# A change to a kernel

A Trainium2 kernel in raw Bass. Each change is traced through the code before it is run; then its result is given, and at the end why.

## The inputs

The reference program's inputs, by name, type and shape:

~~~text
L0_attn_x: float32 [4, 512, 256]
L0_attn_pre_norm_w: float32 [256]
L0_attn_w_a: float32 [256, 256]
L0_attn_w_i: float32 [256, 256]
L0_attn_w_v: float32 [256, 256]
L0_attn_out_proj_w: float32 [256, 256]
L0_attn_decay_bias: float32 [256]
L0_attn_ffn_norm_w: float32 [256]
L0_attn_w_gate_up: float32 [256, 2048]
L0_attn_w_down: float32 [1024, 256]
L0_ffn_w_router: float32 [256, 8]
L0_ffn_w_fc: float32 [8, 256, 256]
L0_ffn_w_proj: float32 [8, 256, 256]
~~~

## The kernel

This version passes the check below. Parts that the changes do not touch are left out, as marked.

~~~python
import concourse.bass as bass
from concourse import mybir
from contextlib import ExitStack
ALU = mybir.AluOpType
ACT = mybir.ActivationFunctionType
F32 = mybir.dt.float32
F32R = mybir.dt.float32r
F16 = mybir.dt.float16
BF16 = mybir.dt.bfloat16
I32 = mybir.dt.int32
U32 = mybir.dt.uint32
AX = mybir.AxisListType
P = 128
SCAN = 64
LN_EPS = 1e-5
RMS_EPS = 1e-6
DECAY_MIN = 1e-10
GAIN_MIN = 1e-4
LOW = -3.0e38
KB = 1024
class Chain:
    def __init__(self, eng, sem):
        self.eng, self.sem, self.n = eng, sem, 0
    def step(self, ins):
        ins.then_inc(self.sem, 1)
        self.n += 1
        self.eng.wait_ge(self.sem, self.n)
def recurrent_moe_block(nc, x, pre_norm_w, w_a, w_i, w_v, out_proj_w, decay_bias, ffn_norm_w,
                        w_gate_up, w_down, w_router, w_fc, w_proj, out):
    B, S, D = x.shape
    E = w_router.shape[1]
    FF = w_down.shape[0]
    K = D // P
    J = S // P
    T = B * J
    M = FF // P
    TOP = 2
    XG = 4
    YB = 4
    N = T * P
    ROW = D + E
    NB = (TOP * T * P - E) // P + E
# ... lines 43 to 45 left out
    xh_dram = nc.dram_tensor("xh_dram", [N + P, ROW], F32, kind="Internal").ap()
    xh_t = xh_dram[0:N, 0:D].rearrange("(b j p) d -> b p j d", p=P, j=J)
    acc_dram = [nc.dram_tensor(f"acc{u}_dram", [N + P, D], F32, kind="Internal").ap() for u in range(2)]
    acc_t = [a[0:N].rearrange("(b j p) d -> b p j d", p=P, j=J) for a in acc_dram]
    with ExitStack() as ctx:
        def sem(name):
            return ctx.enter_context(nc.semaphore(name))
        ROOM = 212000
        arena = ctx.enter_context(nc.sbuf_tensor("arena", [P, ROOM // 4], F32))
        ORIGIN = nc.sbuf_base - ROOM
        top = [0]
        def room(size):
            at = top[0]
            top[0] = (at + size + 31) // 32 * 32
            assert top[0] <= ROOM, top[0]
            return at
        SIZE = {F32: 4, F32R: 4, F16: 2, BF16: 2, I32: 4, U32: 4}
        def put(name, shape, dt=F32, at=None):
            size = SIZE[dt]
            for n in shape[1:]:
                size *= n
            at = room(size) if at is None else at
            return nc.alloc_sbuf_tensor_at(name, shape, dt, offset=ORIGIN + at)
        pre_w, ffn_w, bias = put("pre_w", [P, K]), put("ffn_w", [P, K]), put("bias", [P, K])
        ident, ones = put("ident", [P, P]), put("ones", [P, P])
        before, ones_bf = put("before", [P, P], BF16), put("ones_bf", [P, P], BF16)
# ... lines 72 to 80 left out
        stats, mv = put("stats", [P, T, 6]), put("mv", [P, T, 2])
        tv, rn1, nb1, negm = put("tv", [P, T]), put("rn1", [P, T]), put("nb1", [P, T]), put("negm", [P, T])
        q, q2, qt = put("q", [P, T]), put("q2", [P, T]), put("qt", [P, T])
        prob = put("prob", [P, TOP, T])
# ... lines 85 to 90 left out
        def halves(name, shape, hi, lo):
            return put(name + "_hi", shape, F32R, hi), put(name + "_lo", shape, F32R, lo), put(name + "_raw", shape, F32, lo)
        Wgu = halves("Wgu", [P, K, 2 * FF], room(16 * KB), room(16 * KB))
        Wd = halves("Wd", [P, M, D], room(8 * KB), room(8 * KB))
        Wfc_hi_at, Wfc_lo_at = room(16 * KB), room(16 * KB)
        Wfc = halves("Wfc", [P, E, K, D], Wfc_hi_at, Wfc_lo_at)
        Wpj_hi_at, Wpj_lo_at = room(16 * KB), room(16 * KB)
        Wpj = halves("Wpj", [P, E, K, D], Wpj_hi_at, Wpj_lo_at)
        Waiv_at = Wpj_lo_at
        Waiv = halves("Waiv", [P, K, 3 * D], Waiv_at, Waiv_at + 6 * KB)
        Wo = put("Wo", [P, K, D])
        hT = [(put(f"hT{u}_hi", [P, K, S], F32R, at), put(f"hT{u}_lo", [P, K, S], F32R, at + 4 * KB))
              for u, at in enumerate((Wpj_hi_at, Wpj_hi_at + 8 * KB))]
        slot_at = [room(8 * KB) for _ in range(3)]
        dec = [put(f"dec{b}", [P, K, S], F32, slot_at[b % 3]) for b in range(B)]
        gi = [put(f"gi{b}", [P, K, S], F32, slot_at[b % 3] + 4 * KB) for b in range(B)]
        cum_at = room(4 * KB)
        cum = put("cum", [P, K, S], F32, cum_at)
        X = [put(f"X{b}", [P, J, D]) for b in range(B)]
        h2T_at = [room(8 * KB), slot_at[1]]
        h2T = [(put(f"h2T{u}_hi", [P, K, S], F32R, at), put(f"h2T{u}_lo", [P, K, S], F32R, at + 4 * KB))
               for u, at in enumerate(h2T_at)]
        gu_at = room(4 * KB)
        gu = [put(f"gu{u}", [P, S], F32, gu_at + 2 * KB * u) for u in range(2)]
        guT_at = room(8 * KB)
        gain = [put(f"gain{b}", [P, K, S], F32, at)
                for b, at in enumerate((cum_at, Wpj_hi_at, Wpj_hi_at + 4 * KB, cum_at))]
        guT = [(put(f"guT{u}_hi", [P, S], F32R, guT_at + 4 * KB * u),
                put(f"guT{u}_lo", [P, S], F32R, guT_at + 4 * KB * u + 2 * KB)) for u in range(2)]
        xhT = [put(f"xhT{u}", [P, K, S], F32, guT_at + 4 * KB * u) for u in range(2)]
        moe_at = room(20 * KB - 256)
        at_lane = put("at_lane", [P, TOP * T, P], F16, moe_at)
        zero = put("zero", [P, ROW], F32, moe_at)
        id_block = put("id_block", [P, TOP * T, NB + 1], F16, moe_at + 8 * KB)
        h2_first = put("h2_first", [P, J, D], F32, moe_at + 8 * KB + 2560)
        junk_first = put("junk_first", [P, J, D], BF16, moe_at + 8 * KB + 2560)
        over = [moe_at + 12 * KB + 2560]
        def small(name, shape, dt=F32):
            size = SIZE[dt]
            for n in shape[1:]:
                size *= n
            at = over[0]
            over[0] = (at + size + 31) // 32 * 32
            return put(name, shape, dt, at)
        logit, lg2, tmp = small("logit", [P, T, E]), small("lg2", [P, T, E]), small("tmp", [P, T, E])
        best, first = small("best", [P, TOP, T]), small("first", [P, TOP, T])
# ... lines 137 to 146 left out
        hi_f, lo_f = small("hi_f", [P, TOP * T]), small("lo_f", [P, TOP * T])
        assert over[0] <= moe_at + 20 * KB - 256
        over = [Wpj_lo_at + 12 * KB]
        at_block = small("at_block", [P, TOP * T, NB + 1], F16)
        past, expert_f = small("past", [P, NB + 1, E]), small("expert_f", [P, NB + 1])
        assert over[0] <= Wpj_lo_at + 16 * KB
        over = [moe_at]
        xg = [small(f"xg{u}", [P, ROW]) for u in range(XG)]
        xgT = [(small(f"xgT{u}_hi", [P, K, P], F32R), small(f"xgT{u}_lo", [P, K, P], F32R)) for u in range(2)]
        act_e = [small(f"act_e{u}", [P, D]) for u in range(2)]
        aT = [(small(f"aT{u}_hi", [P, K, P], F32R), small(f"aT{u}_lo", [P, K, P], F32R)) for u in range(2)]
        yb = [small(f"yb{u}", [P, D]) for u in range(YB)]
        assert over[0] <= moe_at + 20 * KB - 256
        h2 = [h2_first] + [put("h2", [P, J, D], F32, cum_at)] * (B - 1)
        junk = [junk_first] + [put("junk", [P, J, D], BF16, cum_at)] * (B - 1)
        ps = ctx.enter_context(nc.psum_tensor("ps", [P, 8, 512], F32))
        x_loaded = [sem(f"x_loaded{b}") for b in range(B)]
        small_loaded, router_loaded, wo_loaded = sem("small_loaded"), sem("router_loaded"), sem("wo_loaded")
        consts_ready = sem("consts_ready")
        w_hi, w_lo, we_lo = sem("w_hi"), sem("w_lo"), sem("we_lo")
        dve_chain, pool_chain = sem("dve_chain"), sem("pool_chain")
        var_ready, rstd_ready, xh_ready = sem("var_ready"), sem("rstd_ready"), sem("xh_ready")
        xh_stored = [sem(f"xh_stored{b}") for b in range(B)]
        xT_done, hT_hi, hT_split, xhT_copied = sem("xT_done"), sem("hT_hi"), sem("hT_split"), sem("xhT_copied")
        logit_done, logit_copied = sem("logit_done"), sem("logit_copied")
        q2_ready, q_ready = sem("q2_ready"), sem("q_ready")
        zero_row, zero_stored = sem("zero_row"), sem("zero_stored")
        x_copied = sem("x_copied")
        aiv_done, a_ready, ig_ready, iv_ready = sem("aiv_done"), sem("a_ready"), sem("ig_ready"), sem("iv_ready")
        square_ready, sqrt_ready, signal_ready, rec_ready = (sem("square_ready"), sem("sqrt_ready"),
                                                             sem("signal_ready"), sem("rec_ready"))
# ... lines 178 to 194 left out
        def rows(w):
            return w.rearrange("(k p) n -> p k n", p=P)
# ... lines 197 to 205 left out
        FFN_FIRST, FFN_ALL = 6, len(pieces)
# ... lines 207 to 210 left out
        ALL = len(pieces)
        UNDER_SCAN, UNDER_ROUTING = ALL - 4, ALL - 1
        w_loaded = [sem(f"w_loaded{n}") for n in range(ALL)]
        TX, LOGIT = 0, 7
        T1, T2, FC, PJ = 2, 3, 6, 7
        DOWN = 4
        def rec_bank(b, n):
            return 2 + (6 * b + n) % 5
        def rec_taken(b, n):
            return (a_ready, ig_ready, iv_ready)[n // 2], K * b + n % 2 + 1
        FIRST = 4
        LAST = 19
        PROJECT = {5: 1, 9: 2, 15: 3}
        TURN = {6: 1, 12: 2, 18: 3}
        def first_block(d):
            return sum((3 if e == LAST else 2) + (e in PROJECT) + (e in TURN) for e in range(FIRST, d))
        def blocks_of(d):
            return range(first_block(d), first_block(d) + (3 if d == LAST else 2))
        def block_after(d):
            return first_block(d) + 2
        assert blocks_of(LAST)[-1] == NB - 1
        def added(i):
            return y_added[i % 2], 16 * (i // 2 + 1)
        def gu_bank(d):
            if d < FIRST:
                return 2 * ((d + 1) % 2)
            return 0 if d <= LAST else 2 * ((d - LAST) % 2)
        def gu_bank_before(d):
            for e in range(d - 1, -1, -1):
                if gu_bank(e) == gu_bank(d):
                    return e
            return None
        PRODUCTS = ((0, 0), (0, 1), (1, 0))
        block = ctx.enter_context(nc.Block())
        @block.sync
        def _(sp):
            def load_x(b):
                sp.dma_start(X[b][:, :, :], x_t[b]).then_inc(x_loaded[b], 16)
            def load_piece(n):
                sp.dma_start(pieces[n][1][2], pieces[n][0]).then_inc(w_loaded[n], 16)
# ... lines 251 to 267 left out
            sp.dma_start(acc_dram[0][0:N], x.rearrange("b s d -> (b s) d")).then_inc(x_copied, 16)
            sp.wait_ge(aiv_done, 6 * B)
            for n in range(UNDER_SCAN, UNDER_ROUTING):
                load_piece(n)
# ... lines 272 to 286 left out
        def _(pe):
            def product(dst, lhs, rhs, start, stop, group=False):
                return nc.tensor.matmul(dst, lhs, rhs, start=start, stop=stop, skip_group_check=group)
            def keep_clock(n, bank):
                for _ in range(n):
                    nc.tensor.matmul(ps[:, bank, 0:P], ones_bf[:, :], before[:, :], start=True, stop=True)
            def transpose_tokens(src, bank, done):
                for k in range(K):
                    for j in range(J):
                        last = nc.tensor.transpose(ps[:, bank + k, j * P:(j + 1) * P],
                                                   src[:, j, k * P:(k + 1) * P], ident[:, :])
                last.then_inc(done, 1)
            def transpose_x(c):
                pe.wait_ge(xh_ready, c + 1)
                if c:
                    pe.wait_ge(xhT_copied, c)
                transpose_tokens(X[c], TX, xT_done)
            def logits(c):
                pe.wait_ge(xhT_copied, c + 1)
                if c == 0:
                    pe.wait_ge(router_loaded, 16)
                for j in range(J):
                    t = J * c + j
                    for k in range(K):
                        last = nc.tensor.matmul(ps[:, LOGIT, t * E:(t + 1) * E], xhT[c % 2][:, k, j * P:(j + 1) * P],
                                                Wr[:, k, :], start=k == 0, stop=k == K - 1)
                last.then_inc(logit_done, 1)
            def aiv(b, n):
                what, r = n // 2, n % 2
                if n == 0:
                    pe.wait_ge(hT_split, K * (b + 1))
                    if b == 0:
                        pe.wait_ge(w_lo, 3)
                p = 6 * b + n - 5
                if p >= 0:
                    pe.wait_ge(*rec_taken(p // 6, p % 6))
                col = what * D + r * P
                for m, (l, h) in enumerate(PRODUCTS):
                    for k in range(K):
                        last = product(ps[:, rec_bank(b, n), :], Waiv[l][:, k, col:col + P], hT[b % 2][h][:, k, :],
                                       m + k == 0, m == 2 and k == K - 1)
                last.then_inc(aiv_done, 1)
            def output_projection(b, side):
                if side == 0:
                    pe.wait_ge(rec_ready, K * (b + 1))
                    if b == 0:
                        pe.wait_ge(wo_loaded, 16)
                        pe.wait_ge(xhT_copied, B)
                    else:
                        pe.wait_ge(*[(gu_ready, d + 1) for d in PROJECT if PROJECT[d] == b][0])
                for j in (2 * side, 2 * side + 1):
                    for k in range(K):
                        last = nc.tensor.matmul(ps[:, side, (j % 2) * D:(j % 2 + 1) * D],
                                                dec[b][:, k, j * P:(j + 1) * P], Wo[:, k, :], start=k == 0, stop=k == K - 1)
                last.then_inc(o_done, 1)
            def transpose_h2(b, k):
                if k == 0:
                    pe.wait_ge(h2_ready, b + 1)
                    if b == 0:
                        pe.wait_ge(x1_done, J)
                    else:
                        pe.wait_ge(*[(gu_ready, d + 1) for d in TURN if TURN[d] == b][0])
                for j in range(J):
                    last = nc.tensor.transpose(ps[:, k, j * P:(j + 1) * P], h2[b][:, j, k * P:(k + 1) * P], ident[:, :])
                last.then_inc(h2T_done, 1)
            def count():
                pe.wait_ge(both_ready, 1)
                bothv = both[:, :, :].rearrange("p e t -> p (e t)")
                nc.tensor.matmul(ps[:, 7, 0:E * T], before[:, :], bothv, start=True, stop=True)
                nc.tensor.matmul(ps[:, 7, E * T:2 * E * T], ones_bf[:, :], bothv, start=True, stop=True).then_inc(count_done, 1)
            def slots():
                pe.wait_ge(a_ready, K * B)
                for k in range(TOP):
                    pe.wait_ge(block_ready, k + 1)
                    pe.wait_ge(lane_ready, 2 * k + 2)
                    for n in range(k * T, (k + 1) * T):
                        last = nc.tensor.matmul(ps[:, 6, 0:NB + 1], at_lane[:, n, :], id_block[:, n, :],
                                                start=n == 0, stop=n == TOP * T - 1)
                last.then_inc(slots_done, 1)
# ... lines 366 to 396 left out
            def down(d, js=range(J)):
# ... lines 398 to 404 left out
                for j in js:
                    for n, (l, h) in enumerate(PRODUCTS):
                        last = product(ps[:, DOWN + j // 2, (j % 2) * D:(j % 2 + 1) * D],
                                       guT[d % 2][l][:, j * P:(j + 1) * P], Wd[h][:, m, :],
                                       m == 0 and j % 2 == 0 and n == 0, m == M - 1 and n == 2, True)
                if js[-1] == J - 1:
                    last.then_inc(down_done, 1)
            pe.wait_ge(consts_ready, 1)
            keep_clock(56, 7)
            transpose_x(0)
            keep_clock(24, 7)
            for n in range(4):
                aiv(0, n)
            transpose_x(1)
            aiv(0, 4)
            aiv(0, 5)
            logits(0)
            aiv(1, 0)
            aiv(1, 1)
            transpose_x(2)
            for n in range(2, 4):
                aiv(1, n)
            logits(1)
            for n in range(4, 6):
                aiv(1, n)
            transpose_x(3)
            logits(2)
            output_projection(0, 0)
            output_projection(0, 1)
            logits(3)
            for n in range(4):
                aiv(2, n)
            count()
            transpose_h2(0, 0)
            transpose_h2(0, 1)
            aiv(2, 4)
            aiv(2, 5)
            for n in range(6):
                aiv(3, n)
            for d in range(FIRST):
                gate_up(d, 0)
                gate_up(d, 1)
                if d == 2:
                    slots()
                if d:
                    down(d - 1)
# ... lines 451 to 453 left out
            def load_experts(i):
                n = min(XG, NB - i)
                regs = sets[i // XG % 2][:n]
                pe.reg_load(regs, expert_u[0:1, i:i + n])
                for v, reg in enumerate(regs):
                    expert[i + v] = pe.snap(reg, min_val=0, max_val=E - 1)
            def block_transpose(bank, src, done):
                for k in range(K):
                    last = nc.tensor.transpose(ps[:, bank, k * P:(k + 1) * P], src[:, k * P:(k + 1) * P], ident[:, :])
                last.then_inc(done, 1)
            def layer(bank, lhs, w, v, done):
                for n, (l, h) in enumerate(PRODUCTS):
                    for k in range(K):
                        last = product(ps[:, bank, 0:D], lhs[l][:, k, :], w[h][:, v, k, :],
                                       n + k == 0, n == 2 and k == K - 1)
                last.then_inc(done, 1)
# ... lines 470 to 542 left out
        def _(act):
            A = nc.scalar
            def weights_hi(n):
                if n == UNDER_SCAN:
                    act.wait_ge(aiv_done, 6 * B)
                    act.wait_ge(signal_ready, K * 3)
                act.wait_ge(w_loaded[n], 16)
                A.activation(pieces[n][1][0], pieces[n][1][2], ACT.Copy).then_inc(w_hi, 1)
            def normalise_x(c):
                act.wait_ge(rstd_ready, c + 1)
                for j in range(J):
                    t = J * c + j
                    last = A.activation(X[c][:, j, :], X[c][:, j, :], ACT.Identity, scale=rn1[:, t:t + 1],
                                        bias=nb1[:, t:t + 1])
                last.then_inc(xh_ready, 1)
            def store_xh(c):
                act.wait_ge(xh_ready, c + 1)
                act.dma_start(xh_t[c], X[c][:, :, :]).then_inc(xh_stored[c], 16)
            def split_h(c):
                act.wait_ge(xT_done, c + 1)
                if c == 0:
                    act.wait_ge(small_loaded, 48)
                if c >= 2:
                    act.wait_ge(aiv_done, 6 * (c - 1))
                for k in range(K):
                    A.activation(hT[c % 2][0][:, k, :], ps[:, TX + k, :], ACT.Copy,
                                 scale=pre_w[:, k:k + 1]).then_inc(hT_hi, 1)
            def copy_xh(c):
                act.wait_ge(hT_split, K * (c + 1))
                if c >= 2:
                    act.wait_ge(logit_done, c - 1)
                A.activation(xhT[c % 2][:, :, :], ps[:, TX:TX + 2, :], ACT.Copy).then_inc(xhT_copied, 1)
            def decay(b, r):
                act.wait_ge(aiv_done, 6 * b + r + 1)
                if b == 3:
                    act.wait_ge(o_done, 2)
                A.activation(dec[b][:, r, :], ps[:, rec_bank(b, r), :], ACT.Sigmoid, bias=bias[:, r:r + 1]).then_inc(a_ready, 1)
            def input_gate(b, r):
                act.wait_ge(aiv_done, 6 * b + 3 + r)
                A.activation(gi[b][:, r, :], ps[:, rec_bank(b, 2 + r), :], ACT.Sigmoid).then_inc(ig_ready, 1)
            def decay_squares(b):
                for r in range(K):
                    act.wait_ge(a_ready, K * b + r + 1)
                    if b in (1, 2):
                        act.wait_ge(aiv_done, 6 * 3)
                    if b == 3:
                        act.wait_ge(rec_ready, r + 1)
                    A.activation(gain[b][:, r, :], dec[b][:, r, :], ACT.Square).then_inc(square_ready, 1)
            def gains(b):
                for r in range(K):
                    act.wait_ge(square_ready, K * b + r + 1)
                    A.activation(gain[b][:, r, :], gain[b][:, r, :], ACT.Sqrt, scale=-1.0,
                                 bias=one[:, 0:1]).then_inc(sqrt_ready, 1)
            def squares(b):
                for j in range(J):
                    act.wait_ge(x1_done, J * b + j + 1)
                    last = A.activation(junk[b][:, j, :], X[b][:, j, :], ACT.Square, accum_out=ssq[:, J * b + j:J * b + j + 1])
                last.then_inc(ssq_ready, 1)
            def normalise(b):
                act.wait_ge(rn2_ready, b + 1)
                for j in range(J):
                    last = A.activation(h2[b][:, j, :], X[b][:, j, :], ACT.Copy, scale=rn2[:, J * b + j:J * b + j + 1])
                last.then_inc(h2_ready, 1)
            def split_h2(b):
                if b >= 2:
                    act.wait_ge(u_done, M * (b - 1))
                for k in range(K):
                    act.wait_ge(h2T_done, K * b + k + 1)
                    A.activation(h2T[b % 2][0][:, k, :], ps[:, k, :], ACT.Copy,
                                 scale=ffn_w[:, k:k + 1]).then_inc(h2T_hi, 1)
            def probabilities():
                act.wait_ge(gap_ready, 1)
                for k, sign in enumerate((1.0, -1.0)):
                    A.activation(prob[:, k, :], gap[:, :], ACT.Sigmoid, scale=sign).then_inc(prob_ready, 1)
            def gate(d):
                act.wait_ge(g_done, d + 1)
                if d >= 2:
                    act.wait_ge(gu_split, d - 1)
                A.activation(gu[d % 2][:, :], ps[:, gu_bank(d), :], ACT.Sigmoid if d < 2 else ACT.Silu).then_inc(sg_ready, 1)
            def split_gu(d):
                act.wait_ge(gu_ready, d + 1)
                if d >= 2:
                    act.wait_ge(down_done, d - 1)
                if d < 2:
                    act.wait_ge(logit_done, B)
                A.activation(guT[d % 2][0][:, :], gu[d % 2][:, :], ACT.Copy).then_inc(gu_hi, 1)
            flat = "p k n -> p (k n)"
            def block_in(i):
                act.wait_ge(t1_done, i + 1)
                if i >= 2:
                    act.wait_ge(fc_done, i - 1)
                A.activation(xgT[i % 2][0][:, :, :].rearrange(flat), ps[:, T1, 0:D], ACT.Copy).then_inc(xg_hi, 1)
            def block_y(i):
                act.wait_ge(pj_done, i + 1)
                act.wait_ge(p_ready, i + 1)
                if i >= YB:
                    act.wait_ge(*added(i - YB))
                A.activation(yb[i % YB][:, :], ps[:, PJ, 0:D], ACT.Copy,
                             scale=p_slot[:, i % 4:i % 4 + 1]).then_inc(y_ready, 1)
            def block_middle(i):
                act.wait_ge(t2_done, i + 1)
                if i >= 2:
                    act.wait_ge(pj_done, i - 1)
                A.activation(aT[i % 2][0][:, :, :].rearrange(flat), ps[:, T2, 0:D], ACT.Copy).then_inc(a_hi, 1)
            def block_relu(i):
                act.wait_ge(fc_done, i + 1)
                if i >= 2:
                    act.wait_ge(t2_done, i - 1)
                A.activation(act_e[i % 2][:, :], ps[:, FC, 0:D], ACT.Relu).then_inc(relu_done, 1)
            act.wait_ge(consts_ready, 1)
            for dst, src in ((pre_w, pre_norm_w), (ffn_w, ffn_norm_w), (bias, decay_bias)):
                act.dma_start(dst[:, :], src.rearrange("(k p) -> p k", p=P),
                              allow_slow_non_contiguous=True).then_inc(small_loaded, 16)
            for n in range(3):
                weights_hi(n)
            normalise_x(0)
            store_xh(0)
            normalise_x(1)
            split_h(0)
            copy_xh(0)
            store_xh(1)
            decay(0, 0)
            decay(0, 1)
            normalise_x(2)
            input_gate(0, 0)
            input_gate(0, 1)
            split_h(1)
            decay_squares(0)
            gains(0)
            copy_xh(1)
            store_xh(2)
            normalise_x(3)
            decay(1, 0)
            decay(1, 1)
            split_h(2)
            copy_xh(2)
            store_xh(3)
            input_gate(1, 0)
            input_gate(1, 1)
            split_h(3)
            copy_xh(3)
            weights_hi(3)
            squares(0)
            weights_hi(4)
            normalise(0)
            decay(2, 0)
            decay(2, 1)
            weights_hi(5)
            input_gate(2, 0)
            input_gate(2, 1)
            split_h2(0)
            decay_squares(1)
            decay_squares(2)
            decay(3, 0)
            decay(3, 1)
            probabilities()
            weights_hi(6)
            input_gate(3, 0)
            input_gate(3, 1)
            weights_hi(7)
            gate(0)
            decay_squares(3)
            weights_hi(8)
            split_gu(0)
            gate(1)
# ... lines 708 to 755 left out
        def _(dve):
            chain = Chain(dve, dve_chain)
            V = nc.vector
            def statistics(c):
                dve.wait_ge(x_loaded[c], 16)
                for t in range(J * c, J * (c + 1)):
                    last = V.bn_stats(stats[:, t, :], X[c][:, t % J, :])
                chain.step(last)
                for t in range(J * c, J * (c + 1)):
                    last = V.bn_aggr(mv[:, t, :], stats[:, t, :])
                chain.step(last)
                V.tensor_scalar(negm[:, J * c:J * (c + 1)], mv[:, J * c:J * (c + 1), 0], -1.0, None, ALU.mult)
                V.tensor_scalar(tv[:, J * c:J * (c + 1)], mv[:, J * c:J * (c + 1), 1], 1.0 + RMS_EPS,
                                LN_EPS * RMS_EPS, ALU.mult, ALU.add).then_inc(var_ready, 1)
            def split_h(c):
                for k in range(K):
                    dve.wait_ge(hT_hi, K * c + k + 1)
                    V.scalar_tensor_tensor(out=hT[c % 2][1][:, k, :], in0=ps[:, TX + k, :], scalar=pre_w[:, k:k + 1],
                                           in1=hT[c % 2][0][:, k, :].bitcast(F32), op0=ALU.mult,
                                           op1=ALU.subtract).then_inc(hT_split, 1)
            def scales():
                chain.step(V.tensor_scalar(q2[:, :], mv[:, :, 1], LN_EPS, None, ALU.add))
                chain.step(V.reciprocal(qt[:, :], q2[:, :]))
                chain.step(V.tensor_tensor(qt[:, :], qt[:, :], mv[:, :, 1], ALU.mult))
                V.tensor_scalar(q2[:, :], qt[:, :], RMS_EPS, None, ALU.add).then_inc(q2_ready, 1)
            def gated_value(b, r):
                dve.wait_ge(ig_ready, K * b + r + 1)
                dve.wait_ge(aiv_done, 6 * b + 5 + r)
                V.tensor_tensor(gi[b][:, r, :], gi[b][:, r, :], ps[:, rec_bank(b, 4 + r), :], ALU.mult).then_inc(iv_ready, 1)
            def signal(b, r):
                dve.wait_ge(sqrt_ready, K * b + r + 1)
                dve.wait_ge(iv_ready, K * b + r + 1)
                V.scalar_tensor_tensor(out=gi[b][:, r, :], in0=gain[b][:, r, :], scalar=GAIN_MIN, in1=gi[b][:, r, :],
                                       op0=ALU.max, op1=ALU.mult).then_inc(signal_ready, 1)
            def cumulate(b, r):
                dve.wait_ge(square_ready, K * b + r + 1)
                dve.wait_ge(signal_ready, K * (3 if b == 1 else b) + r + 1)
                if b >= 2:
                    dve.wait_ge(h2T_done, K * b)
                chain.step(V.tensor_scalar(dec[b][:, r, :], dec[b][:, r, :], DECAY_MIN, None, ALU.max))
                chain.step(V.tensor_tensor_scan(cum[:, r, :], restart[:, :], dec[b][:, r, :], 0.0, ALU.max, ALU.mult))
            def recur(b, r):
                chain.step(V.scalar_tensor_tensor(out=gi[b][:, r, :], in0=cum[:, r, :], scalar=1.0, in1=gi[b][:, r, :],
                                                  op0=ALU.min, op1=ALU.mult))
                V.tensor_tensor_scan(dec[b][:, r, :], dec[b][:, r, :], gi[b][:, r, :], 0.0,
                                     ALU.mult, ALU.add).then_inc(rec_ready, 1)
            def add_residual(b, side):
                dve.wait_ge(q_ready, 1)
                dve.wait_ge(xh_stored[b], 16)
                dve.wait_ge(o_done, 2 * b + side + 1)
                for j in (2 * side, 2 * side + 1):
                    V.scalar_tensor_tensor(out=X[b][:, j, :], in0=X[b][:, j, :], scalar=q[:, J * b + j:J * b + j + 1],
                                           in1=ps[:, side, (j % 2) * D:(j % 2 + 1) * D],
                                           op0=ALU.mult, op1=ALU.add).then_inc(x1_done, 1)
            def split_h2(b):
                for k in range(K):
                    dve.wait_ge(h2T_hi, K * b + k + 1)
                    V.scalar_tensor_tensor(out=h2T[b % 2][1][:, k, :], in0=ps[:, k, :], scalar=ffn_w[:, k:k + 1],
                                           in1=h2T[b % 2][0][:, k, :].bitcast(F32), op0=ALU.mult,
                                           op1=ALU.subtract).then_inc(h2T_split, 1)
            def take_logits():
                dve.wait_ge(logit_done, B)
                ins = V.tensor_copy(logit[:, :, :], ps[:, LOGIT, 0:T * E].rearrange("p (t e) -> p t e", e=E))
                ins.then_inc(logit_copied, 1)
            def top_two():
                dve.wait_ge(logit_copied, 1)
                te = [P, T, E]
                rank_te = rank8[:, None, :].to_broadcast(te)
                work = logit
                for k in range(TOP):
                    chain.step(V.tensor_reduce(best[:, k, :], work[:, :, :], AX.X, ALU.max))
                    chain.step(V.tensor_tensor(tmp[:, :, :], work[:, :, :], best[:, k, :, None].to_broadcast(te),
                                               ALU.is_equal))
                    chain.step(V.tensor_tensor(tmp[:, :, :], tmp[:, :, :], rank_te, ALU.mult))
                    chain.step(V.tensor_reduce(first[:, k, :], tmp[:, :, :], AX.X, ALU.max))
                    chain.step(V.tensor_tensor(mask[:, k, :, :], rank_te, first[:, k, :, None].to_broadcast(te),
                                               ALU.is_equal))
                    if k == 0:
                        chain.step(V.scalar_tensor_tensor(out=lg2[:, :, :], in0=mask[:, 0, :, :], scalar=LOW,
                                                          in1=logit[:, :, :], op0=ALU.mult, op1=ALU.add))
                        work = lg2
                V.tensor_tensor(both[:, :, :].rearrange("p e t -> p t e"), mask[:, 0, :, :], mask[:, 1, :, :],
                                ALU.add).then_inc(both_ready, 1)
                dve.wait_ge(q_ready, 1)
                chain.step(V.tensor_tensor(gap[:, :], best[:, 0, :], best[:, 1, :], ALU.subtract))
                V.tensor_tensor(gap[:, :], gap[:, :], q[:, :], ALU.mult).then_inc(gap_ready, 1)
            def take_counts():
                dve.wait_ge(count_done, 1)
                flat = "p e t -> p (e t)"
                before_ps, count_ps = ps[:, 7, 0:E * T], ps[:, 7, E * T:2 * E * T]
                chain.step(V.tensor_tensor_scan(upto[:, :, :].rearrange(flat), ones[:, :], count_ps, 0.0,
                                                ALU.mult, ALU.add))
                chain.step(V.tensor_tensor(upto[:, :, :].rearrange(flat), upto[:, :, :].rearrange(flat), count_ps,
                                           ALU.subtract))
                V.tensor_tensor(slot[:, :, :].rearrange(flat), upto[:, :, :].rearrange(flat), before_ps, ALU.add)
                ins = V.tensor_reduce(cnt_e[:, :], count_ps.rearrange("p (e t) -> p e t", t=T), AX.X, ALU.add)
                ins.then_inc(count_taken, 1)
            def place_tokens():
                dve.wait_ge(count_taken, 1)
                chain.step(V.tensor_scalar(cnt_i[:, :], cnt_e[:, :], float(P - 1), None, ALU.add))
                chain.step(V.tensor_scalar(nblk_i[:, :], cnt_i[:, :], 7, None, ALU.logical_shift_right))
                chain.step(V.tensor_copy(nblk[:, :], nblk_i[:, :]))
                chain.step(V.tensor_tensor_scan(blk_end[:, :], ones[:, 0:E], nblk[:, :], 0.0, ALU.mult, ALU.add))
                chain.step(V.tensor_tensor(shift[:, :], blk_end[:, :], nblk[:, :], ALU.subtract))
                chain.step(V.scalar_tensor_tensor(out=shift[:, :], in0=shift[:, :], scalar=float(P),
                                                  in1=upto[:, :, 0], op0=ALU.mult, op1=ALU.subtract))
                chain.step(V.tensor_tensor(slot[:, :, :], slot[:, :, :], shift[:, :, None].to_broadcast([P, E, T]),
                                           ALU.add))
                for k in range(TOP):
                    last = V.tensor_tensor(picked[:, k, :, :], mask[:, k, :, :],
                                           slot[:, :, :].rearrange("p e t -> p t e"), ALU.mult)
                chain.step(last)
                chain.step(V.tensor_reduce(slot_f[:, :], picked[:, :, :, :].rearrange("p k t e -> p (k t) e"),
                                           AX.X, ALU.add))
                chain.step(V.tensor_copy(slot_i[:, :], slot_f[:, :]))
                V.tensor_scalar(hi_i[:, :], slot_i[:, :], 7, None, ALU.logical_shift_right)
                chain.step(V.tensor_scalar(lo_i[:, :], slot_i[:, :], P - 1, None, ALU.bitwise_and))
                V.tensor_copy(hi_f[:, :], hi_i[:, :])
                chain.step(V.tensor_copy(lo_f[:, :], lo_i[:, :]))
            def blocks(k):
                tb = [P, T, NB + 1]
                mine = slice(k * T, (k + 1) * T)
                chain.step(V.tensor_tensor(at_block[:, mine, :], lane16[:, None, 0:NB + 1].to_broadcast(tb),
                                           hi_f[:, mine, None].to_broadcast(tb), ALU.is_equal))
                V.tensor_tensor(id_block[:, mine, :], at_block[:, mine, :],
                                token[:, :, None].to_broadcast(tb), ALU.mult).then_inc(block_ready, 1)
            def lanes(part):
                if part == 0:
                    dve.wait_ge(zero_stored, 48)
                n = TOP * T // 4
                mine = slice(part * n, (part + 1) * n)
                V.tensor_tensor(at_lane[:, mine, :], lane16[:, None, :].to_broadcast([P, n, P]),
                                lo_f[:, mine, None].to_broadcast([P, n, P]), ALU.is_equal).then_inc(lane_ready, 1)
            def experts():
                be = [P, NB + 1, E]
                chain.step(V.tensor_tensor(past[:, :, :], blk_end[:, None, :].to_broadcast(be),
                                           lane[:, 0:NB + 1, None].to_broadcast(be), ALU.is_le))
                chain.step(V.tensor_reduce(expert_f[:, :], past[:, :, :], AX.X, ALU.add))
                V.tensor_scalar(expert_u[:, :], expert_f[:, :], float(E - 1), None, ALU.min)
                V.tensor_scalar(one_of[:, :, 0], past[:, :, 0], -1.0, 1.0, ALU.mult, ALU.add)
                V.tensor_tensor(one_of[:, :, 1:E], past[:, :, 0:E - 1], past[:, :, 1:E],
                                ALU.subtract).then_inc(experts_ready, 1)
            def token_weights():
                dve.wait_ge(prob_ready, TOP)
# ... lines 900 to 907 left out
            def block_list():
                dve.wait_ge(slots_done, 1)
                chain.step(V.tensor_scalar(row_of[:, :], ps[:, 6, 0:NB + 1], 0.0, lane_p[:, 0:1], ALU.is_equal,
                                           ALU.mult))
                V.scalar_tensor_tensor(out=gather_u[:, :], in0=ps[:, 6, 0:NB + 1], scalar=float(N), in1=row_of[:, :],
                                       op0=ALU.add, op1=ALU.add).then_inc(routed, 1)
            def weights_lo(n):
                dve.wait_ge(w_hi, n + 1)
                hi, lo, raw = pieces[n][1]
                V.tensor_tensor(lo, raw, hi.bitcast(F32), ALU.subtract).then_inc(we_lo, 1)
            def gate(d):
                dve.wait_ge(sg_ready, d + 1)
                chain.step(V.tensor_tensor(gu[d % 2][:, :], gu[d % 2][:, :], ps[:, gu_bank(d), :], ALU.mult))
            def up(d):
                if d >= 2:
                    dve.wait_ge(sg_ready, d + 1)
                dve.wait_ge(u_done, d + 1)
                V.tensor_tensor(gu[d % 2][:, :], gu[d % 2][:, :], ps[:, gu_bank(d) + 1, :],
                                ALU.mult).then_inc(gu_ready, 1)
            def split_gu(d):
                dve.wait_ge(gu_hi, d + 1)
                V.tensor_tensor(guT[d % 2][1][:, :], gu[d % 2][:, :], guT[d % 2][0][:, :].bitcast(F32),
                                ALU.subtract).then_inc(gu_split, 1)
            def take_down(b):
                dve.wait_ge(h2_ready, b + 1)
                dve.wait_ge(down_done, M * (b + 1))
                for side in range(2):
                    two = X[b][:, 2 * side:2 * side + 2, :].rearrange("p j d -> p (j d)")
                    last = V.tensor_tensor(two, two, ps[:, DOWN + side, :], ALU.add)
                last.then_inc(down_added, 1)
            def add_down(b):
                dve.wait_ge(acc_added[b], 32)
                dve.wait_ge(down_done, M * (b + 1))
                for side in range(2):
                    two = X[b][:, 2 * side:2 * side + 2, :].rearrange("p j d -> p (j d)")
                    V.tensor_tensor(two, two, ps[:, DOWN + side, :], ALU.add).then_inc(out_ready, 1)
            def block_weight(i):
                dve.wait_ge(t1_done, i + 1)
                if i >= 2:
                    dve.wait_ge(p_ready, i - 1)
                if i >= 4:
                    dve.wait_ge(y_ready, i - 3)
                V.scalar_tensor_tensor(out=picks[:, i % 2, :], in0=xg[i % XG][:, D:ROW], scalar=1.0,
                                       in1=one_of[:, i, :], op0=ALU.mult, op1=ALU.mult,
                                       accum_out=p_slot[:, i % 4:i % 4 + 1]).then_inc(p_ready, 1)
            flat = "p k n -> p (k n)"
            def block_in(i):
                dve.wait_ge(xg_hi, i + 1)
                V.tensor_tensor(xgT[i % 2][1][:, :, :].rearrange(flat), ps[:, T1, 0:D],
                                xgT[i % 2][0][:, :, :].rearrange(flat).bitcast(F32), ALU.subtract).then_inc(xg_split, 1)
            def block_square(i):
                dve.wait_ge(relu_done, i + 1)
                V.tensor_tensor(act_e[i % 2][:, :], ps[:, FC, 0:D], act_e[i % 2][:, :], ALU.mult).then_inc(act_ready, 1)
            def block_middle(i):
                dve.wait_ge(a_hi, i + 1)
                V.tensor_tensor(aT[i % 2][1][:, :, :].rearrange(flat), ps[:, T2, 0:D],
                                aT[i % 2][0][:, :, :].rearrange(flat).bitcast(F32), ALU.subtract).then_inc(a_split, 1)
            statistics(0)
            statistics(1)
            split_h(0)
            statistics(2)
            dve.wait_ge(consts_ready, 1)
            V.tensor_copy(lane16[:, :], lane_i[:, :])
            V.tensor_copy(token[:, :], token_i[:, :])
            chain.step(V.tensor_copy(lane[:, :], lane_i[:, :]))
            V.tensor_scalar(lane_p[:, :], token[:, 0:1], float(N), None, ALU.add)
            chain.step(V.tensor_scalar(rank8[:, :], lane[:, 0:E], -1.0, float(E), ALU.mult, ALU.add))
            statistics(3)
            split_h(1)
            gated_value(0, 0)
            gated_value(0, 1)
            scales()
            signal(0, 0)
            signal(0, 1)
            cumulate(0, 0)
            recur(0, 0)
            split_h(2)
            cumulate(0, 1)
            recur(0, 1)
            split_h(3)
            gated_value(1, 0)
            gated_value(1, 1)
            add_residual(0, 0)
            add_residual(0, 1)
            take_logits()
            top_two()
            take_counts()
            place_tokens()
            split_h2(0)
            gated_value(2, 0)
            gated_value(2, 1)
            blocks(0)
            blocks(1)
            gated_value(3, 0)
            gated_value(3, 1)
            lanes(0)
# ... lines 1004 to 1083 left out
        def _(pool):
            chain = Chain(pool, pool_chain)
            G = nc.gpsimd
# ... lines 1087 to 1103 left out
            def root_x(c):
                pool.wait_ge(var_ready, c + 1)
                mine = slice(J * c, J * (c + 1))
                chain.step(G.tensor_tensor(rn1[:, mine], tv[:, mine], minus_half[:, mine], ALU.pow))
                G.tensor_tensor(nb1[:, mine], rn1[:, mine], negm[:, mine], ALU.mult).then_inc(rstd_ready, 1)
            def root_q():
                pool.wait_ge(q2_ready, 1)
                G.tensor_tensor(q[:, :], q2[:, :], half[:, :], ALU.pow).then_inc(q_ready, 1)
            def root_h2(b):
                pool.wait_ge(ssq_ready, b + 1)
                mine = slice(J * b, J * (b + 1))
                chain.step(G.tensor_scalar(sn[:, mine], ssq[:, mine], 1.0 / D, RMS_EPS, ALU.mult, ALU.add))
                G.tensor_tensor(rn2[:, mine], sn[:, mine], minus_half[:, mine], ALU.pow).then_inc(rn2_ready, 1)
            def weights_lo(n):
                pool.wait_ge(w_hi, n + 1)
                hi, lo, raw = pieces[n][1]
                G.tensor_tensor(lo, raw, hi.bitcast(F32), ALU.subtract).then_inc(w_lo, 1)
            def gather(i):
                if i >= XG:
                    pool.wait_ge(t1_done, i - XG + 1)
                    pool.wait_ge(p_ready, i - XG + 1)
                pool.indirect_dma_start(out=xg[i % XG][:, :], out_offset=None, in_=xh_dram,
                                        in_offset=bass.IndirectOffsetOnAxis(ap=gather_u[:, i:i + 1], axis=0)
                                        ).then_inc(xg_loaded[i % XG], 16)
            def scatter(i):
                pool.wait_ge(y_ready, i + 1)
                if i >= 2:
                    pool.wait_ge(*added(i - 2))
                pool.indirect_dma_start(out=acc_dram[i % 2], in_=yb[i % YB][:, :], in_offset=None, compute_op=ALU.add,
                                        out_offset=bass.IndirectOffsetOnAxis(ap=gather_u[:, i:i + 1], axis=0)
                                        ).then_inc(y_added[i % 2], 16)
            def add_sum(u, b):
                pool.dma_start(X[b][:, :, :], acc_t[u][b], accum_op=ALU.add).then_inc(acc_added[b], 16)
# ... lines 1137 to 1184 left out
_INS = ["L0_attn_x", "L0_attn_pre_norm_w", "L0_attn_w_a", "L0_attn_w_i", "L0_attn_w_v", "L0_attn_out_proj_w",
        "L0_attn_decay_bias", "L0_attn_ffn_norm_w", "L0_attn_w_gate_up", "L0_attn_w_down", "L0_ffn_w_router",
        "L0_ffn_w_fc", "L0_ffn_w_proj"]
_OUTS = [((4, 512, 256), "float32")]
def kernel(**inputs):
# ... lines 1190 to 1195 left out
    for name in _INS:
        a = _np.ascontiguousarray(inputs[name])
        arrays[f"in_{name}_dram"] = a
        args.append(nc.dram_tensor(f"in_{name}_dram", a.shape, _mybir.dt.from_np(a.dtype), kind="ExternalInput").ap())
    for i, (shape, dtype) in enumerate(_OUTS):
        dt = _mybir.dt.from_np(_np.dtype(dtype))
        args.append(nc.dram_tensor(f"out_{i}_dram", shape, dt, kind="ExternalOutput").ap())
# ... lines 1203 to 1207 left out
~~~

## The check

Each version is built for the chip and then run in the instruction-level simulator with its race detector on. The run must end, and the outputs must be finite and agree with the reference within bounds. A version can fail by a data race, a semaphore race, a deadlock, NaN or inf, wrong values, a read of memory that it has not written, or a refusal by the build. The simulator fills memory that was never written with NaN and refuses most reads of bytes that still belong to an earlier tile.

## Change 1, to the kernel above

~~~diff
--- before.py
+++ after.py
@@ -165,7 +165,8 @@
         consts_ready = sem("consts_ready")
         w_hi, w_lo, we_lo = sem("w_hi"), sem("w_lo"), sem("we_lo")
         dve_chain, pool_chain = sem("dve_chain"), sem("pool_chain")
-        var_ready, rstd_ready, xh_ready = sem("var_ready"), sem("rstd_ready"), sem("xh_ready")
+        var_ready, rstd_ready = sem("var_ready"), sem("rstd_ready")
+        xh_ready = [sem(f"xh_ready{b}") for b in range(B)]
         xh_stored = [sem(f"xh_stored{b}") for b in range(B)]
         xT_done, hT_hi, hT_split, xhT_copied = sem("xT_done"), sem("hT_hi"), sem("hT_split"), sem("xhT_copied")
         logit_done, logit_copied = sem("logit_done"), sem("logit_copied")
@@ -297,7 +298,7 @@
                                                    src[:, j, k * P:(k + 1) * P], ident[:, :])
                 last.then_inc(done, 1)
             def transpose_x(c):
-                pe.wait_ge(xh_ready, c + 1)
+                pe.wait_ge(xh_ready[c], 1)
                 if c:
                     pe.wait_ge(xhT_copied, c)
                 transpose_tokens(X[c], TX, xT_done)
@@ -413,32 +414,32 @@
             keep_clock(56, 7)
             transpose_x(0)
             keep_clock(24, 7)
-            for n in range(4):
-                aiv(0, n)
+            aiv(0, 0)
+            aiv(0, 1)
             transpose_x(1)
+            aiv(0, 2)
+            aiv(0, 3)
+            logits(0)
             aiv(0, 4)
             aiv(0, 5)
-            logits(0)
+            transpose_x(2)
             aiv(1, 0)
+            logits(1)
             aiv(1, 1)
-            transpose_x(2)
-            for n in range(2, 4):
-                aiv(1, n)
-            logits(1)
-            for n in range(4, 6):
-                aiv(1, n)
             transpose_x(3)
             logits(2)
+            aiv(1, 2)
+            logits(3)
+            aiv(1, 3)
             output_projection(0, 0)
             output_projection(0, 1)
-            logits(3)
-            for n in range(4):
+            aiv(1, 4)
+            aiv(1, 5)
+            count()
+            for n in range(6):
                 aiv(2, n)
-            count()
             transpose_h2(0, 0)
             transpose_h2(0, 1)
-            aiv(2, 4)
-            aiv(2, 5)
             for n in range(6):
                 aiv(3, n)
             for d in range(FIRST):
@@ -554,9 +555,9 @@
                     t = J * c + j
                     last = A.activation(X[c][:, j, :], X[c][:, j, :], ACT.Identity, scale=rn1[:, t:t + 1],
                                         bias=nb1[:, t:t + 1])
-                last.then_inc(xh_ready, 1)
+                last.then_inc(xh_ready[c], 1)
             def store_xh(c):
-                act.wait_ge(xh_ready, c + 1)
+                act.wait_ge(xh_ready[c], 1)
                 act.dma_start(xh_t[c], X[c][:, :, :]).then_inc(xh_stored[c], 16)
             def split_h(c):
                 act.wait_ge(xT_done, c + 1)
@@ -657,37 +658,35 @@
                 weights_hi(n)
             normalise_x(0)
             store_xh(0)
-            normalise_x(1)
             split_h(0)
             copy_xh(0)
+            normalise_x(1)
             store_xh(1)
             decay(0, 0)
             decay(0, 1)
-            normalise_x(2)
+            split_h(1)
+            copy_xh(1)
             input_gate(0, 0)
             input_gate(0, 1)
-            split_h(1)
+            store_xh(2)
             decay_squares(0)
+            split_h(2)
             gains(0)
-            copy_xh(1)
-            store_xh(2)
-            normalise_x(3)
+            copy_xh(2)
+            store_xh(3)
+            split_h(3)
+            copy_xh(3)
             decay(1, 0)
             decay(1, 1)
-            split_h(2)
-            copy_xh(2)
-            store_xh(3)
+            weights_hi(3)
             input_gate(1, 0)
             input_gate(1, 1)
-            split_h(3)
-            copy_xh(3)
-            weights_hi(3)
+            weights_hi(4)
+            weights_hi(5)
             squares(0)
-            weights_hi(4)
-            normalise(0)
             decay(2, 0)
             decay(2, 1)
-            weights_hi(5)
+            normalise(0)
             input_gate(2, 0)
             input_gate(2, 1)
             split_h2(0)
@@ -767,6 +766,13 @@
                 V.tensor_scalar(negm[:, J * c:J * (c + 1)], mv[:, J * c:J * (c + 1), 0], -1.0, None, ALU.mult)
                 V.tensor_scalar(tv[:, J * c:J * (c + 1)], mv[:, J * c:J * (c + 1), 1], 1.0 + RMS_EPS,
                                 LN_EPS * RMS_EPS, ALU.mult, ALU.add).then_inc(var_ready, 1)
+            def normalise_x(c):
+                dve.wait_ge(rstd_ready, c + 1)
+                for j in range(J):
+                    t = J * c + j
+                    last = V.tensor_scalar(X[c][:, j, :], X[c][:, j, :], mv[:, t, 0:1], rn1[:, t:t + 1],
+                                           ALU.subtract, ALU.mult)
+                last.then_inc(xh_ready[c], 1)
             def split_h(c):
                 for k in range(K):
                     dve.wait_ge(hT_hi, K * c + k + 1)
@@ -973,25 +979,27 @@
             V.tensor_scalar(lane_p[:, :], token[:, 0:1], float(N), None, ALU.add)
             chain.step(V.tensor_scalar(rank8[:, :], lane[:, 0:E], -1.0, float(E), ALU.mult, ALU.add))
             statistics(3)
+            normalise_x(2)
             split_h(1)
+            normalise_x(3)
+            scales()
             gated_value(0, 0)
             gated_value(0, 1)
-            scales()
+            split_h(2)
             signal(0, 0)
             signal(0, 1)
             cumulate(0, 0)
             recur(0, 0)
-            split_h(2)
+            split_h(3)
             cumulate(0, 1)
             recur(0, 1)
-            split_h(3)
+            take_logits()
+            top_two()
             gated_value(1, 0)
             gated_value(1, 1)
+            take_counts()
             add_residual(0, 0)
             add_residual(0, 1)
-            take_logits()
-            top_two()
-            take_counts()
             place_tokens()
             split_h2(0)
             gated_value(2, 0)
~~~

### Trace

1. The diff, in order.
 - `xh_ready` becomes four semaphores, one per batch.
 - `transpose_x` waits on `xh_ready[c]` for 1.
 - The PE order is rewritten: `aiv` (banks 2 to 6), `transpose_x` (banks 0 and 1), `logits` (bank 7), `output_projection(0, ·)`, `count`, `transpose_h2`.
 - ACT's `normalise_x` and `store_xh` use `xh_ready[c]`.
 - The ACT order is rewritten: `normalise_x(2)` and `(3)` leave it, and `split_h`, `copy_xh`, `decay`, `weights_hi`, `squares` and `normalise` move.
 - DVE gains `normalise_x(c)`, which touches `X[c]`, `mv` and `rn1`.
 - The DVE order is rewritten: `normalise_x(2)`, `normalise_x(3)`, `scales`, `split_h`, `take_logits`, `top_two`, `take_counts` and `add_residual` move.

2. New DVE operation. `V.tensor_scalar(X[c][:, j, :], X[c][:, j, :], mv[:, t, 0:1], rn1[:, t:t + 1], ALU.subtract, ALU.mult)` gives (x − mean)·rn1. ACT's form was x·rn1 + nb1 with nb1 = rn1·(−mean), so the value is the same up to rounding. Both pointer scalars are F32; the Trainium skill's VectorE page asks that two [P, 1] scalars share a dtype. Input and output coincide exactly, with no shifted overlap.

3. Are its operands ordered? `mv` comes from `bn_aggr`, followed by `chain.step(last)`, which waits on its completion. `rn1` is written by Pool under `chain.step`, and `nb1` then increments `rstd_ready`; the DVE waits for c + 1, so 3 for batch 2 and 4 for batch 3. `X[c]` was loaded under `x_loaded[c]`, which `statistics(c)` awaited on the DVE. The Pool call order is left out. `root_x(c)` itself waits only on `var_ready`, raised to 4 by `statistics(3)` ahead of both new calls; the order of Pool's calls is not guessed at.

4. Are the four semaphores consistent? Batches 0 and 1 are incremented by ACT, 2 and 3 by DVE, each once, with every wait for 1. Splitting the counter keeps DVE's increment for batch 2 from being taken for batch 1. A later write of `X[b]` by `add_residual` waits on `xh_stored[b]` and on `o_done`, which PE raises after its transposes of X.

5. First trip across the engines. PE `transpose_x(0)` needs `xh_ready[0]` = 1. ACT runs `split_h(0)` and DVE `split_h(0)` brings `hT_split` to 2. ACT `copy_xh(0)` sets `xhT_copied` = 1. PE `aiv(0, 0)` and `aiv(0, 1)` set `aiv_done` = 2. `transpose_x(1)` needs `xh_ready[1]`, given by ACT's `normalise_x(1)` right after `copy_xh(0)`, and `xhT_copied` 1. `xT_done` becomes 2.

6. Next stretch. ACT does `decay(0, 0)` and `decay(0, 1)` (`aiv_done` 1 and 2), so `a_ready` = 2, then `split_h(1)`. DVE has passed `normalise_x(2)` by then and does `split_h(1)`, so `hT_split` = 4. `copy_xh(1)` sets `xhT_copied` = 2. PE `aiv(0, 2)` and `(0, 3)` have no bank wait (p = −3 and −2); `logits(0)` gives `logit_done` 1; `aiv(0, 4)` has p = −1; `aiv(0, 5)` has p = 0 and needs `a_ready` 1, which holds. `aiv_done` = 6.

7. Middle trip. `transpose_x(2)` needs `xh_ready[2]` and `xhT_copied` 2: both arrive, and `xT_done` = 3. `aiv(1, 0)` needs `hT_split` 4 and `a_ready` 2 (p = 1, bank 3 on both sides). `logits(1)` needs `xhT_copied` 2. `aiv(1, 1)` has p = 2 and needs `ig_ready` 1, supplied by `input_gate(0, 0)`. `aiv_done` = 8.

8. ACT meanwhile: `input_gate` twice, `store_xh(2)`, `decay_squares(0)`, then `split_h(2)`. With c = 2 the line `act.wait_ge(aiv_done, 6 * (c - 1))` asks for 6, which is met. DVE finishes `normalise_x(3)`, `scales` and both `gated_value(0, ·)` (`aiv_done` 5 and 6), then `split_h(2)`: `hT_split` = 6. ACT runs `gains(0)`, then `copy_xh(2)`, which needs `hT_split` 6 and `logit_done` 1. `xhT_copied` = 3.

9. PE `transpose_x(3)` needs `xh_ready[3]` and `xhT_copied` 3, so `xT_done` = 4. `logits(2)` needs `xhT_copied` 3. `aiv(1, 2)` has p = 3 and needs `ig_ready` 2, which holds; `aiv_done` = 9. Next in PE order is `logits(3)`, whose first line `pe.wait_ge(xhT_copied, c + 1)` asks for 4.

10. Who gives the fourth `xhT_copied`? Only `copy_xh(3)` on ACT, which stands after `split_h(3)`. After `store_xh(3)`, `split_h(3)` passes `xT_done` 4 and reaches `act.wait_ge(aiv_done, 6 * (c - 1))` with c = 3, asking for 12. The wait guards `hT[1]`, which batch 1's `aiv` products still read. The diff leaves this line as it was.

11. Can `aiv_done` reach 12? Its increments are one per `aiv` call: six for batch 0, plus `(1, 0)`, `(1, 1)` and `(1, 2)`, so 9. The three missing, `aiv(1, 3)`, `aiv(1, 4)` and `aiv(1, 5)`, all come after `logits(3)` in PE program order. A PE wait in that stream holds everything behind it. Thus PE waits for `xhT_copied` 4 behind ACT, and ACT waits for `aiv_done` 12 behind PE. In the old order `aiv(1, 5)` preceded `transpose_x(3)`, so 12 was reached first.

12. Could another engine break the cycle? Both increments have a single printed source each. DVE goes on through `signal` and `recur(0, 0)`, then stops in `split_h(3)` on `hT_hi` 7, which the blocked ACT call would raise. No help comes from there.

13. Remaining places, briefly. `output_projection(0, 0)` waits on `rec_ready` 2, and `recur(0, 1)` stands after DVE `split_h(3)`, so it hangs off the same cycle. `take_logits` needs `logit_done` 4, likewise. The new neighbours of `top_two` and `add_residual` lie past the stop. Before the stop, banks 0 and 1 are guarded by `xhT_copied`, which follows `hT_split`, and banks 2 to 6 by `rec_taken`, so no earlier race appears.

14. Weighing. The cycle between `logits(3)` on PE and `split_h(3)` on ACT depends on fixed program orders and fixed counts (9 against 12), so it holds on every schedule. The new DVE normalisation is sound on the printed lines. The forecast is a deadlock during the fourth batch's transposed copy, before any output is written.

Verdict before the run: it deadlocks (chance of passing: 2 in 100).

### Result

The version deadlocked.

~~~text
DeadlockException: Deadlock detected!
simulate(): machine quiescent with 47 timeline(s) still parked — deadlock:
  core 0 I-216: parked on SemWait { wait: SyncWait { sync_type: semaphore, id: 134, ant_name: Some("aiv_done"), wait_mode: sem_ge_imm, wait_value: Some(24), wait_reg: None }, receive_overhead_ns: 0 }
  core 0 I-3565: parked on SemWait { wait: SyncWait { sync_type: semaphore, id: 134, ant_name: Some("aiv_done"), wait_mode: sem_ge_imm, wait_value: Some(12), wait_reg: None }, receive_overhead_ns: 8 }
  core 0 I-447: parked on SemWait { wait: SyncWait { sync_type: semaphore, id: 126, ant_name: Some("xhT_copied"), wait_mode: sem_ge_imm, wait_value: Some(4), wait_reg: None }, receive_overhead_ns: 29 }
  core 0 I-4529: parked on SemWait { wait: SyncWait { sync_type: semaphore, id: 124, ant_name: Some("hT_hi"), wait_mode: sem_ge_imm, wait_value: Some(7), wait_reg: None }, receive_overhead_ns: 7 }
[cut]
~~~

## Trying a fix

Steps 9 to 11 found it: `xhT_copied` 4 is PE's `logits(3)`, `aiv_done` 12 ACT's `split_h(3)`, `hT_hi` 7 the DVE. With `split_h(3)`'s wait for `aiv_done` 12 kept, batch 1's products must precede `logits(3)` and `output_projection(0, 0)`. `aiv(1, 5)` needs `a_ready` 3, so `decay(1, 0)` must then precede `split_h(3)`.

~~~diff
--- before.py
+++ after.py
@@ -430,10 +430,10 @@
             logits(2)
             aiv(1, 2)
+            aiv(1, 3)
+            aiv(1, 4)
+            aiv(1, 5)
             logits(3)
-            aiv(1, 3)
             output_projection(0, 0)
             output_projection(0, 1)
-            aiv(1, 4)
-            aiv(1, 5)
             count()
             for n in range(6):
@@ -675,8 +675,8 @@
             copy_xh(2)
             store_xh(3)
+            decay(1, 0)
+            decay(1, 1)
             split_h(3)
             copy_xh(3)
-            decay(1, 0)
-            decay(1, 1)
             weights_hi(3)
             input_gate(1, 0)
~~~

`aiv(1, 3)` and `aiv(1, 4)` need `iv_ready` 1 and 2, given before DVE's `split_h(3)`. The moved `decay` calls need `aiv_done` 7 and 8, and give `a_ready` 3, so `aiv_done` reaches 12. `output_projection(0, 0)` then finds `xhT_copied` 4. Later, `squares(0)` before `decay(2, 0)` needs `x1_done` 4, which PE supplies before batch 2. The left-out Pool and load orders remain the main risk, likely small. Chance of passing: 88 in 100.

The patched version passed the check.

The pass confirms the reordered streams in the simulator; the patched version was not run on a chip. The patch cures the fault and gives up the early `logits(3)` and `output_projection(0, ·)`, now behind batch 1's products. The hunks were not tested apart, and `aiv(1, 5)` needs only `decay(1, 0)`, not `decay(1, 1)`. The forecast's "`x1_done` 4, which PE supplies" is false: DVE's `add_residual` increments it, after PE's `o_done`.

## Why change 1 failed

The rule, from the code: a wait in one engine's program holds all that follows it there, so no increment that it depends on may stand behind it. Before the change, `aiv(1, 5)` preceded `transpose_x(3)` on PE, and `decay(1, 0)` preceded `split_h(3)` on ACT. A chip would hang too (not run); the Trainium skill's page on debugging hangs lists unsatisfiable semaphore waits as a cause.

The trace in hindsight. The forecast was right, by the real cause; steps 9 to 11 decided it. The recounted `hT_split` 6, `xhT_copied` 3, `ig_ready` 2 and `hT_hi` 7 hold. The trace named no second ring: step 11 names `aiv(1, 5)` but does not look at its wait for `a_ready` 3, which depends on `decay(1, 0)`, behind `split_h(3)` in the failing version. Step 3 left the unprinted Pool call order open; the patched version keeps DVE's `normalise_x`, and its pass shows that this order serves it in the simulator. The failing run did not test step 13's places past the stop; the patched version went through them, in its own order.

To carry over. When an engine's calls are reordered, count the increments that it issues before each of its waits and compare them with every wait on another engine that must pass before that wait can be met, here the buffer-reuse wait in `split_h(3)`. Then check in the same way the waits of the calls that are to supply the missing increments.
